# A change to a kernel

A Trainium2 kernel in raw Bass. Each change is traced through the code before it is run; then its result is given, and at the end why.

## The inputs

From the reference program:

~~~python
kernel_name = 'mk_decoder_preln_d1_seqx_r4_f9f6ab'
~~~

The reference program's inputs, by name, type and shape:

~~~text
x: float32 [8, 256, 256]
ctx_1024: float32 [8, 256, 256]
L0_attn_Wq: float32 [256, 256]
L0_attn_bq: float32 [256]
L0_attn_Wk: float32 [256, 256]
L0_attn_bk: float32 [256]
L0_attn_Wv: float32 [256, 256]
L0_attn_bv: float32 [256]
L0_attn_Wo: float32 [256, 256]
L0_attn_bo: float32 [256]
L0_xattn_Wq: float32 [256, 256]
L0_xattn_Wk: float32 [256, 256]
L0_xattn_Wv: float32 [256, 256]
L0_xattn_Wfc: float32 [256, 256]
L0_ffn_gamma: float32 [256]
L0_ffn_beta: float32 [256]
L0_ffn_Wg: float32 [8, 256]
L0_ffn_W1: float32 [8, 256, 1024]
L0_ffn_b1: float32 [8, 1024]
L0_ffn_W2: float32 [8, 1024, 256]
L0_ffn_b2: float32 [8, 256]
~~~

## The kernel

This version passes the check below. Parts that the changes do not touch are left out, as marked.

~~~python
import concourse.bass as bass
from concourse import mybir
from contextlib import ExitStack
NTOK = 2048
D = 256
F = 1024
E = 8
NI = 16
G = 256
NT = 23
NA = 2 * NT
NROW = NTOK + 128
CONSTS = {}
_at = 0
for _name, _n in (("ident", 128), ("lower", 128), ("ones", 128), ("block", 128), ("head", 8),
                  ("iotas", 128), ("iotaa", NA), ("tri", 64), ("thr", 8), ("tok1", 16),
                  ("iotae", 8), ("iotaem", 8), ("iotag", NT), ("m01", 2), ("spare", 1)):
    CONSTS[_name] = (_at, _at + _n)
    _at += _n
NCONST = _at
class Queue:
    def __init__(self, sem):
        self.sem = sem
        self.count = 0
        self.items = []
    def __call__(self, fn, *waits):
        self.count += 1
        self.items.append((fn, waits, (self.sem, 1)))
        return (self.sem, self.count)
    def dma(self, fn, slot, *waits):
        slot[1] += 16
        self.items.append((fn, waits, (slot[0], 16)))
        return (slot[0], slot[1])
    def wait(self, *waits):
        self.items.append((None, waits, None))
    def run(self, eng):
        met = []
        for fn, waits, inc in self.items:
            for sem, value in waits:
                if not any(s is sem and v >= value for s, v in met):
                    eng.wait_ge(sem, value)
                    met = [(s, v) for s, v in met if s is not sem] + [(sem, value)]
            if fn is not None:
                fn(eng).then_inc(*inc)
class Bank:
    def __init__(self, ap):
        self.ap = ap
        self.read = ()
def decoder_layer(nc, x, ctx_in, ctxT, aw, ab, awo, abo, xw, xwqT, xfc, ff, b1, b2, gb, wg, consts, out):
    fp32 = mybir.dt.float32
    f32r = mybir.dt.float32r
    fp16 = mybir.dt.float16
    bf16 = mybir.dt.bfloat16
    i32 = mybir.dt.int32
    ALU = mybir.AluOpType
    ACT = mybir.ActivationFunctionType
    X = mybir.AxisListType.X
    P = 128
    with ExitStack() as top:
        phase = ExitStack()
        top.enter_context(phase)
        def sem(name):
            return top.enter_context(nc.semaphore(name))
        def sb(name, shape, dt=fp32, where=top):
            return where.enter_context(nc.sbuf_tensor(name, shape, dt))
        pe, act, dve, pool, sp = (Queue(sem(n)) for n in ("s_pe", "s_act", "s_dve", "s_pool", "s_sp"))
        def slot(name):
            return [sem(name), 0]
        banks = [Bank(top.enter_context(nc.psum_tensor(f"bank{i}", [P, 512], fp32))) for i in range(8)]
        logits = banks[7]
        turn = [0]
        def bank():
            b = banks[turn[0] % 7]
            turn[0] += 1
            return b
        xn_d = nc.dram_tensor("xn_rows", [NTOK, D], fp32, kind="Internal").ap()
        cs = sb("cs", [P, NCONST])
        eps = sb("eps", [P, 4])
        xnT_sb = sb("gbT", [P, 2, 2])
        gamma = lambda j: xnT_sb[:, j, 0:1]
        beta = lambda j: xnT_sb[:, j, 1:2]
        idxg = sb("idxg", [P, NA], i32)
        idxs = sb("idxs", [P, NA], i32)
        gs = sb("gs", [P, NA])
        tei = sb("tei", [P, NT], i32)
        zero = sb("zero", [P, D])
        def const(name):
            a, b = CONSTS[name]
            return cs[:, a:b]
        ident = const("ident")
        def pa(name, shape, dt=fp32):
            return sb(name, shape, dt, phase)
        xin = pa("xin", [P, NI, D])
        cin = [pa(f"cin{k}", [P, 2, D]) for k in range(3)]
        cT = [pa(f"cT{k}", [P, 2, 256]) for k in range(3)]
        aw_f = pa("aw_f", [P, 2, 3 * D])
        aw_h = pa("aw_h", [P, 2, 3 * D], f32r)
        aw_l = pa("aw_l", [P, 2, 3 * D], f32r)
        xw_f = pa("xw_f", [P, 2, 3 * D])
        xk_h = pa("xk_h", [P, 2, 2 * D], f32r)
        xk_l = pa("xk_l", [P, 2, 2 * D], f32r)
        awo_f = pa("awo_f", [P, 2, D])
        xqT_f = pa("xqT_f", [P, 2, D])
        xfc_f = pa("xfc_f", [P, 2, D])
        wg_f = pa("wg_f", [P, 2, E])
        ab_f = pa("ab_f", [2, 4 * D])
        ab_t = pa("ab_t", [2, 4 * D])
        ab_h = pa("ab_h", [2, 4 * D], f32r)
        ab_r = pa("ab_r", [2, 4 * D], f32r)
        one_f = pa("one_f", [2, 256])
        one_r = pa("one_r", [2, 256], f32r)
        xln = [pa(f"xln{k}", [P, 2, D]) for k in range(2)]
        xT_h = [pa(f"xT_h{k}", [P, 2, 256], f32r) for k in range(2)]
        xT_l = [pa(f"xT_l{k}", [P, 2, 256], f32r) for k in range(2)]
        tq = pa("tq", [P, 512])
        tk = pa("tk", [P, 2, D])
        phq = [pa(f"phq{k}", [P, 2, 256]) for k in range(2)]
        phk = [pa(f"phk{k}", [P, 2, D]) for k in range(2)]
        va = [pa(f"va{k}", [P, 2, 2, 132]) for k in range(2)]
        kvb = [pa(f"kvb{k}", [P, 2, 136]) for k in range(2)]
        rn = pa("rn", [P, 2, 16])
        rn2 = pa("rn2", [P, 2, 16])
        at_s = [pa(f"at_s{k}", [P, 2, D]) for k in range(2)]
        aT = [pa(f"aT{k}", [P, 2, 256]) for k in range(2)]
        x1 = [pa(f"x1{k}", [P, 2, D]) for k in range(2)]
        xc = [pa(f"xc{k}", [P, 2, D]) for k in range(2)]
        x2l = [pa(f"x2l{k}", [P, 2, D]) for k in range(2)]
# ... lines 128 to 146 left out
        T = {}
        dc = [slot(f"d_c{k}") for k in range(3)]
        dct = [slot(f"d_ct{k}") for k in range(3)]
        def load_ctx(b):
            k = b % 3
            T["c", b] = sp.dma(lambda e: e.dma_start(cin[k][:, :, :],
                                                     ctx_in[b * 256:(b + 1) * 256, :].rearrange("(i p) d -> p i d", p=P)),
                               dc[k], *T.get(("cin_free", k), ()))
        def load_ctxT(b):
            k = b % 3
            T["ct", b] = sp.dma(lambda e: e.dma_start(cT[k][:, :, :],
                                                      ctxT[:, b * 256:(b + 1) * 256].rearrange("(j p) n -> p j n", p=P)),
                                dct[k], *T.get(("cTb_free", k), ()))
        def load_w(q, dst, src, name):
            return q.dma(lambda e: e.dma_start(dst[:, :, :], src.rearrange("(j p) n -> p j n", p=P)), slot(name))
        t_x = []
        def load_x(q):
            return q.dma(lambda e, b=len(t_x): e.dma_start(xin[:, 2 * b:2 * b + 2, :],
                                                           x[b * 256:(b + 1) * 256, :].rearrange("(i p) d -> p i d", p=P)),
                         slot(f"d_x{len(t_x)}"))
        t_x.append(load_x(sp))
        t_cs = act.dma(lambda e: e.dma_start(cs[:, 0:128], consts[:, 0:128]), slot("d_cs"))
        t_aw = load_w(sp, aw_f, aw, "d_aw")
        t_ab = act.dma(lambda e: e.dma_start(ab_f[:, :], ab.partition_broadcast(2)), slot("d_ab"))
        t_c2 = act.dma(lambda e: e.dma_start(cs[:, 128:NCONST], consts[:, 128:NCONST]), slot("d_cs2"))
        load_ctxT(0)
        t_xw = load_w(sp, xw_f, xw, "d_xw")
        t_x.append(load_x(sp))
        load_ctxT(1)
        t_wo = load_w(sp, awo_f, awo, "d_wo")
        t_fc = load_w(sp, xfc_f, xfc, "d_fc")
        load_ctx(0)
        t_xq = load_w(sp, xqT_f, xwqT, "d_xq")
        t_gb = sp.dma(lambda e: e.dma_start(xnT_sb[:, :, :], gb), slot("d_gb"))
        t_wg = load_w(sp, wg_f, wg, "d_wg")
        t_x.append(load_x(sp))
        load_ctx(1)
        t_x.append(load_x(sp))
        load_ctxT(2)
        load_ctx(2)
        for _ in range(4):
            t_x.append(load_x(sp))
        t_z = pool(lambda e: e.memset(zero[:, :], 0.0))
        t_ep = pool(lambda e: e.memset(eps[:, 0:1], -0.5))
        t_on = pool(lambda e: e.memset(one_f[:, :], 1.0))
        t_va = [pool(lambda e, k=k: e.memset(va[k][:, :, :, 128:129], 1.0)) for k in range(2)]
        pool(lambda e: e.memset(eps[:, 1:2], -1.0))
        t_m1 = pool(lambda e: e.memset(eps[:, 2:3], 1.0))
        t_sp = act.dma(lambda e: e.dma_start(out[NTOK:NROW, :], zero[:, :]), slot("d_sp"), t_z)
        one = dve(lambda e: e.tensor_copy(one_r[:, :], one_f[:, :]), t_on)
        def split(q_h, q_l, h, l, src, *w):
            th = q_h(lambda e: e.tensor_copy(h, src), *w)
            tl = q_l(lambda e: e.tensor_tensor(l, src, h.bitcast(fp32), ALU.subtract), th)
            return th, tl
        def norm1(b):
            k = b % 2
            for i in range(2):
                dve(lambda e, i=i: e.bn_stats(st[0][k][:, i, :], xin[:, 2 * b + i, :]), t_x[b])
            for i in range(2):
                t = dve(lambda e, i=i: e.bn_aggr(mv[0][k][:, i, :], st[0][k][:, i, :]), (dve.sem, dve.count - 1))
            t = pool(lambda e: e.tensor_scalar(rs[0][k][:, 0:2], mv[0][k][:, :, 1], 1e-5, None, ALU.add), t)
            t = pool(lambda e: e.tensor_tensor(rs[0][k][:, 2:4], rs[0][k][:, 0:2],
                                               eps[:, 0:1].to_broadcast([P, 2]), ALU.pow), t, t_ep)
            T["rs0", b] = t
        def norm1b(b):
            k = b % 2
            t = T["rs0", b]
            for i in range(2):
                t2 = dve(lambda e, i=i: e.tensor_scalar(xln[k][:, i, :], xin[:, 2 * b + i, :], mv[0][k][:, i, 0:1],
                                                        rs[0][k][:, 2 + i:3 + i], ALU.subtract, ALU.mult),
                         t, *T.get(("xln_free", k), ()))
            T["xln", b] = t2
        def split_act(q_l, h, l, src, *w):
            th = act(lambda e: e.activation(h, src, ACT.Copy), *w)
            tl = q_l(lambda e: e.tensor_tensor(l, src, h.bitcast(fp32), ALU.subtract), th)
            return th, tl
        norm1(0)
        t_awq = split_act(dve, aw_h[:, :, 0:D], aw_l[:, :, 0:D], aw_f[:, :, 0:D], t_aw)
        norm1b(0)
        t_awk = split_act(dve, aw_h[:, :, D:3 * D], aw_l[:, :, D:3 * D], aw_f[:, :, D:3 * D])
        def transposes(src, dst, ready, b):
            def go(e):
                for j in range(2):
                    for i in range(2):
                        last = e.transpose(dst.ap[:, j * 256 + i * 128:j * 256 + i * 128 + 128],
                                           src[:, i, j * 128:(j + 1) * 128], ident)
                return last
            return pe(go, ready, t_cs, *dst.read)
        def ctx_split(b):
            k = b % 2
            th, tl = split(dve, pool, cT_h[k][:, :, :], cT_l[k][:, :, :], cT[b % 3][:, :, :], T["ct", b],
                           *T.get(("cT_free", k), ()))
            T["cTb_free", b % 3] = (tl,)
            T["cT", b] = (th, tl)
        T["qm"] = []
        def bias_split():
            t = dve(lambda e: e.tensor_scalar(ab_f[:, 0:512], ab_f[:, 0:512], 1.0, None, ALU.add), t_ab)
            t = dve(lambda e: e.tensor_copy(ab_h[:, :], ab_f[:, :]), t)
            t = dve(lambda e: e.tensor_tensor(ab_f[:, :], ab_f[:, :], ab_h[:, :].bitcast(fp32), ALU.subtract), t)
            t_b = dve(lambda e: e.tensor_scalar(ab_t[:, :], ab_h[:, :].bitcast(fp32), const("m01")[0:2, 0:1], None, ALU.mult), t, t_c2)
            T["bias"] = dve(lambda e: e.scalar_tensor_tensor(ab_r[:, :], ab_f[:, :], const("m01")[0:2, 1:2], ab_t[:, :],
                                                          ALU.mult, ALU.add), t_b)
        def three(e, o, ah, al, bh, bl, terms, first, last):
            n = 3 * terms
            m = 0
            for t in range(terms):
                for a_, b_ in ((ah, bh), (ah, bl), (al, bh)):
                    r = e.matmul(o, a_(t), b_(t), start=first and m == 0, stop=last and m == n - 1)
                    m += 1
            return r
        def s0(b):
            k = b % 2
            bk = bank()
            t = transposes(xln[k], bk, T["xln", b], b)
            T["xln_free", k] = (t,)
            def post():
                th = act(lambda e: e.activation(xT_h[k][:, :, :], bk.ap[:, :], ACT.Copy), t, *T.get(("xT_free", k), ()))
                tl = dve(lambda e: e.tensor_tensor(xT_l[k][:, :, :], bk.ap[:, :].rearrange("p (j n) -> p j n", j=2),
                                                   xT_h[k][:, :, :].bitcast(fp32), ALU.subtract), th)
                bk.read = (th, tl)
                T["xT", b] = (th, tl)
            return [post]
        def s1q(b):
            k = b % 2
            bq = bank()
            def goq(e):
                for m in range(2):
                    o = bq.ap[:, m * 256:(m + 1) * 256]
                    c = slice(m * 128, (m + 1) * 128)
                    last = three(e, o, lambda t: aw_h[:, t, c], lambda t: aw_l[:, t, c],
                                 lambda t: xT_h[k][:, t, :], lambda t: xT_l[k][:, t, :], 2, m == 0, False)
                return last
            def goqb(e):
                for m in range(2):
                    last = e.matmul(bq.ap[:, m * 256:(m + 1) * 256], ab_r[:, m * 128:(m + 1) * 128], one_r[:, :],
                                    start=False, stop=m == 1)
                return last
            pe(goq, *t_awq, *T["xT", b], *bq.read)
            tq_ = pe(goqb, T["bias"], one)
            def part1():
                tm = dve(lambda e: e.tensor_scalar(tq[:, :], bq.ap[:, :], 1.0, None, ALU.min), tq_, *T.get("tq_free", ()))
                T["tq"] = act(lambda e: e.activation(tq[:, :], tq[:, :], ACT.Exp, bias=eps[:, 1:2]), tm, t_m1)
            def part2():
                td = dve(lambda e: e.tensor_tensor(phq[k][:, :, :].rearrange("p a n -> p (a n)"), tq[:, :], bq.ap[:, :], ALU.max),
                         T["tq"], *T.get(("phq_free", k), ()))
                bq.read = (td,)
                T["tq_free"] = (td,)
                T["phq", b] = td
            return [part1, part2]
        def s1k(b):
            k = b % 2
            bkv = [bank(), bank()]
            tkv = []
            for i in range(2):
                def gokv(e, i=i):
                    o = bkv[i].ap[:, :]
                    c = slice(i * 128, (i + 1) * 128)
                    e.matmul(o, one_r[:, 0:128], ab_r[:, 256:768], start=True, stop=False)
                    return three(e, o, lambda t: xT_h[k][:, t, c], lambda t: xT_l[k][:, t, c],
                                 lambda t: aw_h[:, t, 256:768], lambda t: aw_l[:, t, 256:768], 2, False, True)
                tkv.append(pe(gokv, *t_awk, *bkv[i].read))
            T["xT_free", k] = (tkv[1],)
            tv = []
            def part1():
                for i in range(2):
                    ta = act(lambda e, i=i: e.activation(tk[:, i, :], bkv[i].ap[:, 0:D], ACT.Relu, bias=eps[:, 2:3], scale=-1.0),
                             tkv[i], *T.get("tk_free", ()))
                    act(lambda e, i=i: e.activation(tk[:, i, :], tk[:, i, :], ACT.Exp, scale=-1.0), ta)
                    tv.append(act(lambda e, i=i: e.activation(va[k][:, i, :, 0:128],
                                                              bkv[i].ap[:, D:2 * D].rearrange("p (m n) -> p m n", m=2), ACT.Copy),
                                  *T.get(("va_free", k), ())))
            def part2():
                tks = []
                for i in range(2):
                    td = dve(lambda e, i=i: e.tensor_tensor(phk[k][:, i, :], tk[:, i, :], bkv[i].ap[:, 0:D], ALU.max),
                             tv[i], *T.get(("phk_free", k), ()))
                    bkv[i].read = (td,)
                    tks += [tv[i], td]
                T["tk_free"] = (td,)
                T["phk", b] = tks
            return [part1, part2]
        def s2(b):
            k = b % 2
            bk = bank()
            def go(e):
                for m in range(2):
                    for i in range(2):
                        last = e.matmul(bk.ap[:, m * 132:m * 132 + 129], phk[k][:, i, m * 128:(m + 1) * 128],
                                        va[k][:, i, m, 0:129], start=i == 0, stop=i == 1)
                return last
            t = pe(go, *T["phk", b], *t_va, *bk.read)
            T["phk_free", k] = T["va_free", k] = (t,)
            def post():
                fr = T.get(("kvb_free", k), ())
                ts = []
                for m in range(2):
                    ts.append(dve(lambda e, m=m: e.tensor_tensor(kvb[k][:, m, 0:128], bk.ap[:, m * 132:m * 132 + 128],
                                                                 const("block"), ALU.mult), t, t_c2, *fr))
                    ts.append(dve(lambda e, m=m: e.tensor_scalar(kvb[k][:, m, 128:136], const("head"),
                                                                 bk.ap[:, m * 132 + 128:m * 132 + 129], None, ALU.mult)))
                bk.read = (ts[-1],)
                T["kvb", b] = ts[-1]
            return [post]
        def s3(b):
# ... lines 351 to 353 left out
            for i in range(2):
                def go(e, i=i):
                    for m in range(2):
                        last = e.matmul(bn[i].ap[:, m * 136:(m + 1) * 136], phq[k][:, m, i * 128:(i + 1) * 128],
                                        kvb[k][:, m, :], start=True, stop=True)
                    return last
                tn.append(pe(go, T["phq", b], T["kvb", b], *bn[i].read))
            T["phq_free", k] = T["kvb_free", k] = (tn[1],)
            def post():
                for i in range(2):
                    v = bn[i].ap[:, 0:272].rearrange("p (m n) -> p m n", m=2)
                    t = dve(lambda e, i=i, v=v: e.tensor_scalar(rn[:, i, :].rearrange("p (m h) -> p m h", m=2), v[:, :, 128:136],
                                                           1e-6, None, ALU.add), tn[i])
                    t = dve(lambda e, i=i: e.reciprocal(rn2[:, i, :], rn[:, i, :]), t)
                    for m in range(2):
# ... lines 369 to 374 left out
                T["at", b] = t2
            return [post]
        def s4(b):
            k = b % 2
            bk = bank()
            t = transposes(at_s[k], bk, T["at", b], b)
            T["at_free", k] = (t,)
            def post():
                ta = act(lambda e: e.activation(aT[k][:, :, :], bk.ap[:, :], ACT.Copy), t, *T.get(("aT_free", k), ()))
                bk.read = (ta,)
                T["aT", b] = ta
            return [post]
        def s5(b):
            k = b % 2
            bk = bank()
            def go(e):
                for i in range(2):
                    o = bk.ap[:, i * 256:(i + 1) * 256]
                    e.matmul(o, one_r[:, 0:128], ab_r[:, 768:1024], start=True, stop=False)
                    for j in range(2):
                        last = e.matmul(o, aT[k][:, j, i * 128:(i + 1) * 128], awo_f[:, j, :], start=False, stop=j == 1)
                return last
            t = pe(go, T["aT", b], t_wo, *bk.read)
            T["aT_free", k] = (t,)
            def post():
                td = dve(lambda e: e.tensor_tensor(x1[k][:, :, :], xin[:, 2 * b:2 * b + 2, :],
                                                   bk.ap[:, :].rearrange("p (i n) -> p i n", i=2), ALU.add),
                         t, *T.get(("x1_free", k), ()))
                bk.read = (td,)
                for i in range(2):
                    dve(lambda e, i=i: e.bn_stats(st[1][k][:, i, :], x1[k][:, i, :]), td)
                for i in range(2):
                    ts = dve(lambda e, i=i: e.bn_aggr(mv[1][k][:, i, :], st[1][k][:, i, :]), (dve.sem, dve.count - 1))
                ts = pool(lambda e: e.tensor_scalar(rs[1][k][:, 0:2], mv[1][k][:, :, 1], 1e-5, None, ALU.add), ts)
                ts = pool(lambda e: e.tensor_tensor(rs[1][k][:, 2:4], rs[1][k][:, 0:2],
                                                    eps[:, 0:1].to_broadcast([P, 2]), ALU.pow), ts)
                T["rs1", b] = ts
            def part2():
                for i in range(2):
                    t2 = dve(lambda e, i=i: e.tensor_scalar(x2l[k][:, i, :], x1[k][:, i, :], mv[1][k][:, i, 0:1],
                                                            rs[1][k][:, 2 + i:3 + i], ALU.subtract, ALU.mult),
                             T["rs1", b], *T.get(("x2l_free", k), ()))
                T["x2l", b] = t2
                tp = pool(lambda e: e.tensor_tensor(xc[k][:, :, :], x1[k][:, :, :], cin[b % 3][:, :, :], ALU.add),
                          t2, T["c", b], *T.get(("xc_free", k), ()))
                T["xc", b] = tp
                T["cin_free", b % 3] = (tp,)
                T["x1_free", k] = (t2, tp)
            return [post, None, part2]
        def s6(b):
            k = b % 2
            bk = bank()
            t = transposes(x2l[k], bk, T["x2l", b], b)
            T["x2l_free", k] = (t,)
            def post():
                th = act(lambda e: e.activation(x2T_h[k][:, :, :], bk.ap[:, :], ACT.Copy), t, *T.get(("x2T_free", k), ()))
                tl = dve(lambda e: e.tensor_tensor(x2T_l[k][:, :, :], bk.ap[:, :].rearrange("p (j n) -> p j n", j=2),
                                                   x2T_h[k][:, :, :].bitcast(fp32), ALU.subtract), th)
                bk.read = (th, tl)
                T["x2T", b] = (th, tl)
            return [post]
        def c1(b):
# ... lines 437 to 439 left out
            for i in range(2):
                def go(e, i=i):
                    c = slice(i * 128, (i + 1) * 128)
                    return three(e, bs[i].ap[:, :], lambda t: cT_h[k][:, t, c], lambda t: cT_l[k][:, t, c],
                                 lambda t: xk_h[:, t, :], lambda t: xk_l[:, t, :], 2, True, True)
                tc.append(pe(go, *T["cT", b], *T["xk"], *bs[i].read))
            T["cT_free", k] = (tc[1],)
            def post():
                r = rs[2][k]
                tv = []
                for i in range(2):
                    ta = act(lambda e, i=i: e.activation(junk[:, :], bs[i].ap[:, 0:D], ACT.Square, accum_out=r[:, i:i + 1]),
                             tc[i], *T.get("junk", ()))
                    T["junk"] = (ta,)
                    tv.append(act(lambda e, i=i: e.activation(vsb[k][:, i, :], bs[i].ap[:, D:2 * D], ACT.Copy),
                                  *T.get(("vsb_free", k), ())))
                t = pool(lambda e: e.tensor_scalar(r[:, 2:4], r[:, 0:2], 1e-24, None, ALU.max), tv[1])
                t = pool(lambda e: e.tensor_tensor(r[:, 4:6], r[:, 2:4], eps[:, 0:1].to_broadcast([P, 2]), ALU.pow), t)
                T["rs2", b] = (t, *tv)
            def part2():
                r = rs[2][k]
                t, *tv = T["rs2", b]
                for i in range(2):
                    td = dve(lambda e, i=i: e.scalar_tensor_tensor(wkv[k][:, i, :], bs[i].ap[:, 0:D], r[:, 4 + i:5 + i],
                                                                   vsb[k][:, i, :], ALU.mult, ALU.mult),
                             t, tv[i], *T.get(("wkv_free", k), ()))
                    bs[i].read = (tv[i], td)
                T["vsb_free", k] = (td,)
                T["wkv", b] = td
            return [post, None, part2]
        def c2(b):
            k = b % 2
            bk = bank()
            def go(e):
                for m in range(2):
                    for i in range(2):
                        last = e.matmul(bk.ap[:, m:m + 1], wkv[k][:, i, m * 128:(m + 1) * 128],
                                        const("ones")[:, 0:1], start=i == 0, stop=i == 1)
                return last
            t = pe(go, T["wkv", b], *bk.read)
            T["wkv_free", k] = (t,)
            def post():
                td = dve(lambda e: e.tensor_copy(kvc[:, k, :], bk.ap[:, 0:2]), t)
                bk.read = (td,)
                for m in range(2):
                    t2 = dve(lambda e, m=m: e.tensor_scalar(fcs[k][:, m, :], xfc_f[:, m, :], kvc[:, k, m:m + 1], None, ALU.mult),
                             td, t_fc, *T.get(("fcs_free", k), ()))
                T["fcs", b] = t2
            return [post]
        def c3(b):
            k = b % 2
            bk = bank()
            def go(e):
                for m in range(2):
                    for j in range(2):
                        last = e.matmul(bk.ap[:, m * 256:(m + 1) * 256], xqT_f[:, j, m * 128:(m + 1) * 128],
                                        fcs[k][:, j, :], start=j == 0, stop=j == 1)
                return last
            t = pe(go, T["fcs", b], t_xq, *bk.read)
            T["fcs_free", k] = (t,)
            def post():
                v = bk.ap[:, :].rearrange("p (j n) -> p j n", j=2)
                th = act(lambda e: e.activation(qm_h[k][:, :, D:2 * D], v, ACT.Copy), t, *T.get(("qm_free", k), ()))
                tl = dve(lambda e: e.tensor_tensor(qm_l[k][:, :, D:2 * D], v, qm_h[k][:, :, D:2 * D].bitcast(fp32),
                                                   ALU.subtract), th)
                bk.read = (th, tl)
                T["m", b] = (th, tl)
            return [post]
        dbase = [slot("d_b0"), slot("d_b1")]
        dxn = [slot("d_n0"), slot("d_n1")]
        def s7(b):
            k = b % 2
            bs = [bank(), bank()]
            tc = []
            for i in range(2):
                def go(e, i=i):
                    c = slice(i * 128, (i + 1) * 128)
                    return three(e, bs[i].ap[:, :], lambda t: x2T_h[k][:, t, c], lambda t: x2T_l[k][:, t, c],
                                 lambda t: qm_h[k][:, t, :], lambda t: qm_l[k][:, t, :], 2, True, True)
                tc.append(pe(go, *T["x2T", b], *T["m", b], *T["qm"], *bs[i].read))
            T["x2T_free", k] = T["qm_free", k] = (tc[1],)
            def post():
                r = rs[3][k]
                for i in range(2):
                    ta = act(lambda e, i=i: e.activation(junk[:, :], bs[i].ap[:, 0:D], ACT.Square, accum_out=r[:, i:i + 1]),
                             tc[i], *T.get("junk", ()))
                    T["junk"] = (ta,)
                t = pool(lambda e: e.tensor_scalar(r[:, 2:4], r[:, 0:2], 1e-24, None, ALU.max), ta)
                t = pool(lambda e: e.tensor_tensor(r[:, 4:6], r[:, 2:4], eps[:, 0:1].to_broadcast([P, 2]), ALU.pow), t)
                T["rs3", b] = t
            def part2():
                r = rs[3][k]
                t = T["rs3", b]
                for i in range(2):
                    td = dve(lambda e, i=i: e.scalar_tensor_tensor(x2[k][:, i, :], bs[i].ap[:, D:2 * D], r[:, 4 + i:5 + i],
                                                                   xc[k][:, i, :], ALU.mult, ALU.add),
                             t, T["xc", b], *T.get(("x2_free", k), ()))
                    bs[i].read = (td,)
                T["xc_free", k] = (td,)
                for i in range(2):
                    dve(lambda e, i=i: e.bn_stats(st[2][k][:, i, :], x2[k][:, i, :]), (dve.sem, dve.count - 1))
                for i in range(2):
                    ts = dve(lambda e, i=i: e.bn_aggr(mv[2][k][:, i, :], st[2][k][:, i, :]), (dve.sem, dve.count - 1))
                r4 = rs[4][k]
                var = mv[2][k][:, :, 1]
                ts = pool(lambda e: e.tensor_scalar(r4[:, 0:2], var, 1e-5, None, ALU.add), ts)
                ts = pool(lambda e: e.tensor_tensor(r4[:, 2:4], r4[:, 0:2], eps[:, 0:1].to_broadcast([P, 2]), ALU.pow), ts)
                tr = pool(lambda e: e.tensor_tensor(r4[:, 4:6], r4[:, 2:4], r4[:, 2:4], ALU.mult), ts)
                ts = pool(lambda e: e.tensor_tensor(r4[:, 4:6], r4[:, 4:6], var, ALU.mult), tr)
                ts = pool(lambda e: e.tensor_scalar(r4[:, 4:6], r4[:, 4:6], 1e-5, None, ALU.add), ts)
                ts = pool(lambda e: e.tensor_tensor(r4[:, 6:8], r4[:, 4:6], eps[:, 0:1].to_broadcast([P, 2]), ALU.pow), ts)
                T["rs4", b] = (tr, ts)
# ... lines 552 to 578 left out
            def post():
                for j in range(2):
                    ta = act(lambda e, j=j: e.activation(xnT[k][:, j, :], bk.ap[:, j * 256:(j + 1) * 256], ACT.Identity,
                                                         bias=beta(j), scale=gamma(j)),
                             t, t_gb, *T.get(("xnT_free", k), ()))
                bk.read = (ta,)
                T["xnT", b] = ta
            return [post]
        def s9(b):
            k = b % 2
            def go(e):
                for i in range(2):
                    for j in range(2):
                        c = (2 * b + i) * 8
                        last = e.matmul(logits.ap[:, c:c + 8], xnT[k][:, j, i * 128:(i + 1) * 128], wg_f[:, j, :],
                                        start=j == 0, stop=j == 1)
                return last
            T["lg", b] = pe(go, T["xnT", b], t_wg)
            T["xnT_free", k] = (T["lg", b],)
            return []
        after = []
        def do(stage, b):
            new = stage(b) if 0 <= b < 8 else []
            for parts in after:
                part = parts.pop(0)
                if part is not None:
                    part()
            after[:] = [parts for parts in after if parts]
            if new:
                after.append(new)
# ... lines 609 to 651 left out
        M = sb("M", [P, 2, NI, E])
# ... lines 653 to 681 left out
        def v(fn, *w):
            return dve(fn, (dve.sem, dve.count), *w)
        def bc(ap, n):
            return ap.unsqueeze(2).to_broadcast([P, ap.shape[1], n])
        def rep(ap, n):
            return ap.unsqueeze(1).to_broadcast([P, n, ap.shape[1]])
# ... lines 688 to 692 left out
        L = logits.ap[:, 0:128].rearrange("p (i c) -> p i c", c=E)
# ... lines 694 to 696 left out
        def onehot(src, top_, dst):
            v(lambda e: e.tensor_tensor(w1[:, :, :], src, bc(top_, E), ALU.is_equal))
            v(lambda e: e.scalar_tensor_tensor(w1[:, :, :], w1[:, :, :], -8.0, rep(const("iotae"), NI), ALU.mult, ALU.add))
            v(lambda e: e.tensor_reduce(id1[:, :], w1[:, :, :], X, ALU.min))
            return v(lambda e: e.tensor_tensor(dst, rep(const("iotaem"), NI), bc(id1[:, :], E), ALU.is_equal))
# ... lines 702 to 709 left out
        def gorank(e):
            o = br.ap[:, 0:136].rearrange("p (i c) -> p i c", c=E)
            e.matmul(o, lowb[:, 0:128], Mb[:, :, :], start=True, stop=False)
            for i in range(NI):
                last = e.matmul(o[:, i + 1:NI + 1, :], lowb[:, 128:256],
                                Mb[:, i, :].unsqueeze(1).to_broadcast([P, NI - i, E]), start=False, stop=i == NI - 1)
            return last
# ... lines 717 to 727 left out
        br.read = (tpos,)
# ... lines 729 to 740 left out
        def goinv(e):
            for n in range(32):
                last = e.matmul(bi.ap[:, 0:NA], ohB[:, n, :], mvt[:, n, :], start=n == 0, stop=n == 31)
            return last
# ... lines 745 to 747 left out
        def gates():
# ... lines 749 to 762 left out
            return t_is, tm
        def gates_end(tm):
            bg = bank()
            def go(e):
                for n in range(32):
                    last = e.matmul(bg.ap[:, 0:2 * NA], ohB[:, n, :], mvv[:, n, :, :].rearrange("p a n -> p (a n)"),
                                    start=n == 0, stop=n == 31)
                return last
            t = pe(go, tm, *bg.read)
            v(lambda e: e.tensor_copy(vs[:, :, :], bg.ap[:, 0:2 * NA].rearrange("p (a n) -> p a n", a=2)), t)
            bg.read = ((dve.sem, dve.count),)
            return v(lambda e: e.scalar_tensor_tensor(gs[:, :], vs[:, 1, :], 1.0 / 2048.0, vs[:, 0, :], ALU.mult, ALU.add))
# ... lines 775 to 795 left out
        U = {}
        regs = {}
        def load_w1(g):
            k = g % 2
            def go(e):
                regs[g] = e.value_load(tei[0:1, g:g + 1], min_val=0, max_val=E - 1)
                return e.dma_start(w1r[k][:, :], ff[bass.ds(regs[g], 1), :, 0:2048].rearrange("a p n -> (a p) n"))
            U["w1r", g] = sp.dma(go, dw1[k], t_te, *(ended if g < 2 else ()), *U.get(("w1r_free", k), ()))
            U["bs", g] = sp.dma(lambda e: e.dma_start(bs_[g % 3][:, :],
                                                      ff[bass.ds(regs[g], 1), :, 4096:4104 + D].rearrange("a p n -> (a p) n")),
                                dbs[g % 3], *U.get(("bs_free", g % 3), ()))
        def load_w2(g):
            k = g % 2
            U["w2r", g] = sp.dma(lambda e: e.dma_start(w2r[k][:, :],
                                                       ff[bass.ds(regs[g], 1), :, 2048:4096].rearrange("a p n -> (a p) n")),
                                 dw2[k], *U.get(("w2r_free", k), ()))
        def gather(g):
            k = g % 3
            U["xg", g] = []
            for i in range(2):
                U["xg", g].append(pool.dma(lambda e, i=i: e.indirect_dma_start(
                    out=xg[k][:, i, :], out_offset=None, in_=xn_d[:, :],
                    in_offset=bass.IndirectOffsetOnAxis(ap=idxg[:, 2 * g + i:2 * g + i + 1], axis=0)),
                    dg[2 * k + i], t_ig, *(ended if g < 3 else ()), *U.get(("xg_free", k), ())))
        def split_w(which, g, part):
            raw, h, l = (w1r, w1h, w1l) if which == "w1" else (w2r, w2h, w2l)
            k = g % 2
            c = slice(part * 1024, part * 1024 + 1024)
            th = act(lambda e: e.activation(h[k][:, c], raw[k][:, c], ACT.Copy), U[which + "r", g], *U.get((which + "_free", k), ()))
            tl = dve(lambda e: e.tensor_tensor(l[k][:, c], raw[k][:, c], h[k][:, c].bitcast(fp32), ALU.subtract), th)
            U[which, g, part] = (th, tl)
            U[which + "r_free", k] = (tl,)
        def xpose(g):
            k = g % 2
            bk = bank()
            def go(e):
                for j in range(2):
                    for i in range(2):
                        last = e.transpose(bk.ap[:, j * 256 + i * 128:j * 256 + i * 128 + 128],
                                           xg[g % 3][:, i, j * 128:(j + 1) * 128], ident)
                return last
            t = pe(go, *U["xg", g], *bk.read)
            U["xg_free", g % 3] = (t,)
            for j in range(2):
                ta = act(lambda e, j=j: e.activation(xf[:, j, :], bk.ap[:, j * 256:(j + 1) * 256], ACT.Identity,
                                                     bias=beta(j), scale=gamma(j)), t, *U.get("xf_free", ()))
            bk.read = (ta,)
            th = dve(lambda e: e.tensor_copy(xh[k][:, :, :], xf[:, :, :]), ta, *U.get(("x_free", k), ()))
# ... lines 844 to 846 left out
        def layer1(g, q):
# ... lines 848 to 850 left out
            def go(e):
                for m in range(2):
                    c = slice((2 * q + m) * 128, (2 * q + m + 1) * 128)
                    last = three(e, bk.ap[:, m * 256:(m + 1) * 256], lambda t: w(w1h)[:, t, c], lambda t: w(w1l)[:, t, c],
                                 lambda t: xh[k][:, t, :], lambda t: xl[k][:, t, :], 2, True, True)
                return last
            t = pe(go, *U["w1", g, 0], *U["w1", g, 1], *U["x", g], *bk.read)
            for m in range(2):
                j = 2 * q + m
                ta = act(lambda e, j=j, m=m: e.activation(hf[:, j, :], bk.ap[:, m * 256:(m + 1) * 256],
                                                          ACT.Gelu_apprx_tanh, bias=bs_[g % 3][:, j:j + 1]),
                         t, U["bs", g], *U.get(("hf_free", q // 2), ()))
            bk.read = (ta,)
            if q % 2:
                s = slice(4 * (q // 2), 4 * (q // 2) + 4)
                th = act(lambda e, s=s: e.activation(hh[k][:, s, :], hf[:, s, :], ACT.Copy), ta, *U.get(("h_free", k), ()))
                tl = dve(lambda e, s=s: e.tensor_tensor(hl[k][:, s, :], hf[:, s, :], hh[k][:, s, :].bitcast(fp32),
                                                        ALU.subtract), th)
# ... lines 869 to 872 left out
        def layer2(g, i):
# ... lines 874 to 876 left out
            def go(e):
                c = slice(i * 128, (i + 1) * 128)
                return three(e, bk.ap[:, 0:D], lambda t: hh[k][:, t, c], lambda t: hl[k][:, t, c],
                             lambda t: w(w2h)[:, t, :], lambda t: w(w2l)[:, t, :], 8, True, True)
            t = pe(go, *U["w2", g, 0], *U["w2", g, 1], *U["h", g, 0], *U["h", g, 1], *bk.read)
            td = dve(lambda e: e.tensor_tensor(ya[:, i, :], bk.ap[:, 0:D], bs_[g % 3][:, 8:8 + D], ALU.add),
                     t, *U.get(("ya_free", i), ()))
            bk.read = (td,)
            ty = dve(lambda e: e.tensor_scalar(yb[k][:, i, :], ya[:, i, :], gs[:, 2 * g + i:2 * g + i + 1], None, ALU.mult),
                     td, *U.get(("yb_free", k, i), ()))
            U["ya_free", i] = (ty,)
            before = U.get("scattered", ())
            ts = pool.dma(lambda e: e.indirect_dma_start(
                out=out[:, :], out_offset=bass.IndirectOffsetOnAxis(ap=idxs[:, 2 * g + i:2 * g + i + 1], axis=0),
                in_=yb[k][:, i, :], in_offset=None, compute_op=ALU.add), ds, ty, t_is, t_gs, *before)
            U["scattered"] = (ts,)
            U["yb_free", k, i] = (ts,)
            if i == 1:
                U["w2_free", k] = U["h_free", k] = (t,)
                U["bs_free", g % 3] = (td,)
        load_w1(0)
        load_w2(0)
# ... lines 899 to 928 left out
        block = top.enter_context(nc.Block())
        block.sync(sp.run)
        block.scalar(act.run)
        block.vector(dve.run)
        block.gpsimd(pool.run)
        block.tensor(pe.run)
def _consts():
    import numpy as np
    p = np.arange(128)
    c = np.zeros((128, NCONST), np.float32)
    def put(name, v):
        a, b = CONSTS[name]
        c[:, a:b] = v
    put("ident", np.eye(128))
    put("lower", p[:, None] < p[None, :])
    put("ones", 1.0)
    put("block", p[:, None] // 16 == p[None, :] // 16)
    put("head", p[:, None] // 16 == np.arange(8)[None, :])
    put("iotas", p[None, :])
    put("iotaa", np.arange(NA)[None, :])
    put("tri", (np.arange(8)[:, None] > np.arange(8)[None, :]).reshape(1, 64))
    put("thr", G * np.arange(8)[None, :])
    put("tok1", p[:, None] + 128 * np.arange(16)[None, :] + 1)
    put("iotae", np.arange(8)[None, :])
    put("iotaem", np.arange(8)[None, :] - 8)
    put("iotag", np.arange(NT)[None, :])
    put("m01", p[:, None] == np.arange(2)[None, :])
    put("spare", NTOK + 1 + p[:, None])
    return c
def kernel(**inputs):
    import numpy as np
    import concourse.bacc as bacc
    from concourse import mybir as mb
    from concourse.bass_utils import run_bass_kernel_spmd as run
    a = {k: np.asarray(v) for k, v in inputs.items()}
    ctx = a["ctx_1024"].reshape(NTOK, D)
    p = "L0_attn_"
    q = "L0_xattn_"
    f = "L0_ffn_"
    w1 = a[f + "W1"].reshape(E, 2, 128, F).transpose(0, 2, 1, 3).reshape(E, 128, 2048)
    w2 = a[f + "W2"].reshape(E, 8, 128, D).transpose(0, 2, 1, 3).reshape(E, 128, 2048)
    b1 = a[f + "b1"].reshape(E, 8, 128).transpose(0, 2, 1)
    gb = np.stack([a[f + "gamma"].reshape(2, 128).T, a[f + "beta"].reshape(2, 128).T], axis=2)
    arrays = {
        "x_": a["x"].reshape(NTOK, D),
        "ctx_": ctx,
        "ctxT_": ctx.T,
        "aw_": np.concatenate([a[p + "Wq"].T, a[p + "Wk"].T, a[p + "Wv"].T], axis=1),
        "ab_": np.concatenate([a[p + "bq"], a[p + "bk"], a[p + "bv"], a[p + "bo"]]),
        "awo_": a[p + "Wo"].T,
        "abo_": a[p + "bo"],
        "xw_": np.concatenate([a[q + "Wq"], a[q + "Wk"], a[q + "Wv"]], axis=1),
        "xwqT_": a[q + "Wq"].T,
        "xfc_": a[q + "Wfc"],
        "ff_": np.concatenate([w1, w2, b1, np.broadcast_to(a[f + "b2"][:, None, :], (E, 128, D))], axis=2),
        "b1_": a[f + "b1"],
        "b2_": a[f + "b2"],
        "gb_": gb,
        "wg_": a[f + "Wg"].T,
        "consts_": _consts(),
    }
    arrays = {k: np.ascontiguousarray(v) for k, v in arrays.items()}
    nc = bacc.Bacc("TRN2", target_bir_lowering=False, num_devices=1)
    args = [nc.dram_tensor(k, v.shape, mb.dt.from_np(v.dtype), kind="ExternalInput").ap() for k, v in arrays.items()]
    args.append(nc.dram_tensor("y_", (NROW, D), mb.dt.float32, kind="ExternalOutput").ap())
    decoder_layer(nc, *args)
    r = run(nc, [arrays], core_ids=[0])
    return r.results[0]["y_"][:NTOK].reshape(8, 256, D)
~~~

## The check

Each version is built for the chip and then run in the instruction-level simulator with its race detector on. The run must end, and the outputs must be finite and agree with the reference within bounds. A version can fail by a data race, a semaphore race, a deadlock, NaN or inf, wrong values, a read of memory that it has not written, or a refusal by the build. The simulator fills memory that was never written with NaN and refuses most reads of bytes that still belong to an earlier tile.

## Change 1, to the kernel above

~~~diff
--- before.py
+++ after.py
@@ -46,7 +46,7 @@
     def __init__(self, ap):
         self.ap = ap
         self.read = ()
-def decoder_layer(nc, x, ctx_in, ctxT, aw, ab, awo, abo, xw, xwqT, xfc, ff, b1, b2, gb, wg, consts, out):
+def decoder_layer(nc, x, ctx_in, ctxT, aw, ab, awo, xw, xwqT, xfc, ff, gb, wg, consts, out):
     fp32 = mybir.dt.float32
     f32r = mybir.dt.float32r
     fp16 = mybir.dt.float16
@@ -76,7 +76,8 @@
         xn_d = nc.dram_tensor("xn_rows", [NTOK, D], fp32, kind="Internal").ap()
         cs = sb("cs", [P, NCONST])
         eps = sb("eps", [P, 4])
-        xnT_sb = sb("gbT", [P, 2, 2])
+        xnT_sb = sb("gbT", [P, 2, 3])
+        bq1 = sb("bq1", [P, 2])
         gamma = lambda j: xnT_sb[:, j, 0:1]
         beta = lambda j: xnT_sb[:, j, 1:2]
         idxg = sb("idxg", [P, NA], i32)
@@ -103,10 +104,10 @@
         xqT_f = pa("xqT_f", [P, 2, D])
         xfc_f = pa("xfc_f", [P, 2, D])
         wg_f = pa("wg_f", [P, 2, E])
-        ab_f = pa("ab_f", [2, 4 * D])
-        ab_t = pa("ab_t", [2, 4 * D])
-        ab_h = pa("ab_h", [2, 4 * D], f32r)
-        ab_r = pa("ab_r", [2, 4 * D], f32r)
+        ab_f = pa("ab_f", [2, 3 * D])
+        ab_t = pa("ab_t", [2, 3 * D])
+        ab_h = pa("ab_h", [2, 3 * D], f32r)
+        ab_r = pa("ab_r", [2, 3 * D], f32r)
         one_f = pa("one_f", [2, 256])
         one_r = pa("one_r", [2, 256], f32r)
         xln = [pa(f"xln{k}", [P, 2, D]) for k in range(2)]
@@ -167,6 +168,7 @@
         t_x.append(load_x(sp))
         t_cs = act.dma(lambda e: e.dma_start(cs[:, 0:128], consts[:, 0:128]), slot("d_cs"))
         t_aw = load_w(sp, aw_f, aw, "d_aw")
+        t_gb = act.dma(lambda e: e.dma_start(xnT_sb[:, :, :], gb), slot("d_gb"))
         t_ab = act.dma(lambda e: e.dma_start(ab_f[:, :], ab.partition_broadcast(2)), slot("d_ab"))
         t_c2 = act.dma(lambda e: e.dma_start(cs[:, 128:NCONST], consts[:, 128:NCONST]), slot("d_cs2"))
         load_ctxT(0)
@@ -177,7 +179,6 @@
         t_fc = load_w(sp, xfc_f, xfc, "d_fc")
         load_ctx(0)
         t_xq = load_w(sp, xqT_f, xwqT, "d_xq")
-        t_gb = sp.dma(lambda e: e.dma_start(xnT_sb[:, :, :], gb), slot("d_gb"))
         t_wg = load_w(sp, wg_f, wg, "d_wg")
         t_x.append(load_x(sp))
         load_ctx(1)
@@ -192,6 +193,7 @@
         t_va = [pool(lambda e, k=k: e.memset(va[k][:, :, :, 128:129], 1.0)) for k in range(2)]
         pool(lambda e: e.memset(eps[:, 1:2], -1.0))
         t_m1 = pool(lambda e: e.memset(eps[:, 2:3], 1.0))
+        t_bq1 = pool(lambda e: e.tensor_scalar(bq1[:, :], xnT_sb[:, :, 2], 1.0, None, ALU.add), t_gb)
         t_sp = act.dma(lambda e: e.dma_start(out[NTOK:NROW, :], zero[:, :]), slot("d_sp"), t_z)
         one = dve(lambda e: e.tensor_copy(one_r[:, :], one_f[:, :]), t_on)
         def split(q_h, q_l, h, l, src, *w):
@@ -240,7 +242,7 @@
             T["cT", b] = (th, tl)
         T["qm"] = []
         def bias_split():
-            t = dve(lambda e: e.tensor_scalar(ab_f[:, 0:512], ab_f[:, 0:512], 1.0, None, ALU.add), t_ab)
+            t = dve(lambda e: e.tensor_scalar(ab_f[:, 0:256], ab_f[:, 0:256], 1.0, None, ALU.add), t_ab)
             t = dve(lambda e: e.tensor_copy(ab_h[:, :], ab_f[:, :]), t)
             t = dve(lambda e: e.tensor_tensor(ab_f[:, :], ab_f[:, :], ab_h[:, :].bitcast(fp32), ALU.subtract), t)
             t_b = dve(lambda e: e.tensor_scalar(ab_t[:, :], ab_h[:, :].bitcast(fp32), const("m01")[0:2, 0:1], None, ALU.mult), t, t_c2)
@@ -274,21 +276,21 @@
                     o = bq.ap[:, m * 256:(m + 1) * 256]
                     c = slice(m * 128, (m + 1) * 128)
                     last = three(e, o, lambda t: aw_h[:, t, c], lambda t: aw_l[:, t, c],
-                                 lambda t: xT_h[k][:, t, :], lambda t: xT_l[k][:, t, :], 2, m == 0, False)
+                                 lambda t: xT_h[k][:, t, :], lambda t: xT_l[k][:, t, :], 2, True, True)
                 return last
-            def goqb(e):
+            tq_ = pe(goq, *t_awq, *T["xT", b], *bq.read)
+            def part1():
                 for m in range(2):
-                    last = e.matmul(bq.ap[:, m * 256:(m + 1) * 256], ab_r[:, m * 128:(m + 1) * 128], one_r[:, :],
-                                    start=False, stop=m == 1)
-                return last
-            pe(goq, *t_awq, *T["xT", b], *bq.read)
-            tq_ = pe(goqb, T["bias"], one)
-            def part1():
-                tm = dve(lambda e: e.tensor_scalar(tq[:, :], bq.ap[:, :], 1.0, None, ALU.min), tq_, *T.get("tq_free", ()))
+                    c = slice(m * 256, (m + 1) * 256)
+                    tm = dve(lambda e, m=m, c=c: e.tensor_scalar(tq[:, c], bq.ap[:, c], bq1[:, m:m + 1], 1.0, ALU.add, ALU.min),
+                             tq_, t_bq1, *T.get("tq_free", ()))
                 T["tq"] = act(lambda e: e.activation(tq[:, :], tq[:, :], ACT.Exp, bias=eps[:, 1:2]), tm, t_m1)
             def part2():
-                td = dve(lambda e: e.tensor_tensor(phq[k][:, :, :].rearrange("p a n -> p (a n)"), tq[:, :], bq.ap[:, :], ALU.max),
-                         T["tq"], *T.get(("phq_free", k), ()))
+                for m in range(2):
+                    c = slice(m * 256, (m + 1) * 256)
+                    td = dve(lambda e, m=m, c=c: e.scalar_tensor_tensor(phq[k][:, m, :], bq.ap[:, c], bq1[:, m:m + 1], tq[:, c],
+                                                                        ALU.add, ALU.max),
+                             T["tq"], *T.get(("phq_free", k), ()))
                 bq.read = (td,)
                 T["tq_free"] = (td,)
                 T["phq", b] = td
@@ -301,10 +303,10 @@
                 def gokv(e, i=i):
                     o = bkv[i].ap[:, :]
                     c = slice(i * 128, (i + 1) * 128)
-                    e.matmul(o, one_r[:, 0:128], ab_r[:, 256:768], start=True, stop=False)
+                    e.matmul(o, one_r[:, 0:128], ab_r[:, 0:512], start=True, stop=False)
                     return three(e, o, lambda t: xT_h[k][:, t, c], lambda t: xT_l[k][:, t, c],
                                  lambda t: aw_h[:, t, 256:768], lambda t: aw_l[:, t, 256:768], 2, False, True)
-                tkv.append(pe(gokv, *t_awk, *bkv[i].read))
+                tkv.append(pe(gokv, T["bias"], one, *t_awk, *bkv[i].read))
             T["xT_free", k] = (tkv[1],)
             tv = []
             def part1():
@@ -390,7 +392,7 @@
             def go(e):
                 for i in range(2):
                     o = bk.ap[:, i * 256:(i + 1) * 256]
-                    e.matmul(o, one_r[:, 0:128], ab_r[:, 768:1024], start=True, stop=False)
+                    e.matmul(o, one_r[:, 0:128], ab_r[:, 512:768], start=True, stop=False)
                     for j in range(2):
                         last = e.matmul(o, aT[k][:, j, i * 128:(i + 1) * 128], awo_f[:, j, :], start=False, stop=j == 1)
                 return last
@@ -968,21 +970,18 @@
     w1 = a[f + "W1"].reshape(E, 2, 128, F).transpose(0, 2, 1, 3).reshape(E, 128, 2048)
     w2 = a[f + "W2"].reshape(E, 8, 128, D).transpose(0, 2, 1, 3).reshape(E, 128, 2048)
     b1 = a[f + "b1"].reshape(E, 8, 128).transpose(0, 2, 1)
-    gb = np.stack([a[f + "gamma"].reshape(2, 128).T, a[f + "beta"].reshape(2, 128).T], axis=2)
+    gb = np.stack([a[f + "gamma"].reshape(2, 128).T, a[f + "beta"].reshape(2, 128).T, a[p + "bq"].reshape(2, 128).T], axis=2)
     arrays = {
         "x_": a["x"].reshape(NTOK, D),
         "ctx_": ctx,
         "ctxT_": ctx.T,
         "aw_": np.concatenate([a[p + "Wq"].T, a[p + "Wk"].T, a[p + "Wv"].T], axis=1),
-        "ab_": np.concatenate([a[p + "bq"], a[p + "bk"], a[p + "bv"], a[p + "bo"]]),
+        "ab_": np.concatenate([a[p + "bk"], a[p + "bv"], a[p + "bo"]]),
         "awo_": a[p + "Wo"].T,
-        "abo_": a[p + "bo"],
         "xw_": np.concatenate([a[q + "Wq"], a[q + "Wk"], a[q + "Wv"]], axis=1),
         "xwqT_": a[q + "Wq"].T,
         "xfc_": a[q + "Wfc"],
         "ff_": np.concatenate([w1, w2, b1, np.broadcast_to(a[f + "b2"][:, None, :], (E, 128, D))], axis=2),
-        "b1_": a[f + "b1"],
-        "b2_": a[f + "b2"],
         "gb_": gb,
         "wg_": a[f + "Wg"].T,
         "consts_": _consts(),
~~~

### Trace

1. Hunks in order.
   - Signature: `abo`, `b1`, `b2` go.
   - `xnT_sb` grows from `[P, 2, 2]` to `[P, 2, 3]`, and `bq1` `[P, 2]` is new.
   - `ab_f`, `ab_t`, `ab_h`, `ab_r` shrink from 1024 to 768 columns.
   - `t_gb` moves from the sp queue to the act queue, earlier, on the same slot `d_gb`.
   - A pool `tensor_scalar` writes `bq1` (`t_bq1`).
   - `bias_split` adds 1 to columns 0:256 instead of 0:512.
   - `s1q` drops `goqb`, closes each group, and adds the bias in two DVE ops per part.
   - `s1k` reads `ab_r[:, 0:512]` and gains the waits `T["bias"], one`.
   - `s5` reads `ab_r[:, 512:768]`.
   - On the host, `gb` gains `bq`, `ab_` loses it, and three arrays go.

2. Argument binding. Do the arrays still match by position? The dict order is x, ctx, ctxT, aw, ab, awo, xw, xwqT, xfc, ff, gb, wg, consts, and then `y_`. The new signature reads x, ctx_in, ctxT, aw, ab, awo, xw, xwqT, xfc, ff, gb, wg, consts, out, which is 14 against 14. The printed body uses none of `abo`, `b1`, `b2`; the FFN biases come through `ff` columns 4096:4104+D. Some lines are left out, and nothing printed suggests a use there.

3. Layout of `gb`. `np.stack` of three (128, 2) arrays on axis 2 gives (128, 2, 3), equal to the tile shape. Element [p, j, 2] is bq[j*128+p]. Gamma stays at index 0 and beta at 1, so `xnT_sb[:, j, 0:1]` and `1:2` still name the right bytes. In `s1q`, bank half m has output partition p = channel m*128+p, from `aw_h[:, t, c]` with c = m*128..m*128+127. The scalar `bq1[:, m:m + 1]` is therefore the right per-partition value, and it applies to all 256 token columns of the half.

4. Who writes `bq1` before its first read? The pool op reads `xnT_sb[:, :, 2]`, two elements with step 3, and waits `t_gb` = (d_gb, 16). That is the full count of one DMA, so the data has landed. `t_gb` is assigned before the line of `t_bq1`, so the Python name exists. The DVE op in part1 waits `t_bq1`. Part2 does not name it, but it is later on the DVE queue, and the queue already waited. `Queue.run` skips a wait only when an equal or higher value of that same semaphore has been met, so an earlier wait on `T["rs0", 0]` also covers it. GpSimd touches only SBUF here.

5. Could the moved DMA deadlock? The act queue begins with `t_cs` and then `t_gb`, neither with waits. Pool stops at `t_bq1` until the DMA lands; before it are memsets only. After it come the `norm1(0)` pool ops, on which DVE waits. The act queue reaches `t_gb` without any wait on pool, and its first pool-dependent item, `t_sp` with `t_z`, comes after and waits on an earlier memset. No cycle forms. The cost is only a possible delay.

6. Readers of gamma and beta. The `post` after `s7` waits `t_gb` on act before its Identity activations, as printed. `xpose` is on the same act queue afterwards. The wait is on a semaphore value, so the issuing queue does not matter.

7. PSUM groups in `s1q`. `three(..., 2, True, True)` issues 6 matmuls for m=0, with start on the first and stop on the sixth. Then m=1 starts in the same bank. Does the second start destroy m=0? The Trainium skill's PSUM page says the first-matmul flag clears written bits over the bank and not the data, and m=0 receives no more matmuls. Previously half 0 needed a later bias add, hence the `m == 0` start; with `goqb` removed that need is gone. For m=1, matmul one overwrites columns 256:512 and sets the bits, and the remaining five accumulate. The values are right.

8. Waits lost with `goqb`: `T["bias"]` and `one`. The remaining PE readers of `ab_r` and `one_r` are `gokv` and `s5`. `gokv` now names both waits. `s5(b)` depends on `T["aT", b]`, which runs back through s4, s3, `T["kvb", b]`, s2 and `T["phk", b]` to s1k(b), so PE has passed those waits. Does `T["bias"]` exist when `s1k(0)` is called? The calling loop is left out. The old `s1k` had no bias wait and read `ab_r`, so its safety rested on an earlier `s1q(0)`, which evaluated `T["bias"]`. That order makes the key present.

9. Did PE use the old wait for `t_c2`? `c2` reads `const("ones")` and, apart from `*bk.read`, waits only `T["wkv", b]`. That is a DVE op; DVE executes `bias_split`, whose `t_b` waits `t_c2`. With `bias_split` ahead of `s1q(0)` in the program, and `wkv(0)` issued in part2 of c1, two `do` calls after its stage, the ordering goes through the strict DVE queue. The exact place of `c1(0)` is left out. Should `bias_split` come later on DVE than `wkv(0)`, the old code would have rested on PE's `s1q(0)` wait; the new code has it in `s1k(0)`. This remains a small residue.

10. Bias columns. `ab_` is now bk 0:256, bv 256:512, bo 512:768. Adding 1 to 0:256 makes bk+1. `gokv` adds 0:512 onto an output whose first 256 columns are K and next 256 are V, from `aw_h[:, t, 256:768]`. `s5` adds bo from 512:768, 256 columns onto a 256-wide output. `partition_broadcast(2)` of 768 values fits `[2, 768]`. The split ops use full slices.

11. Formula. part1 gives min(q + bq + 1, 1), then Exp with bias -1 gives exp(min(q', 0)). part2 gives max(q + (bq+1), tq). For q' = 2: tq = 1 and the result is 3. For q' = -1: tq = e^-1 and max(0, 0.368) = 0.368. This is the old function.

12. Operand legality. part1 `tensor_scalar` has one PSUM input, an fp32 pointer scalar and an immediate. part2 `scalar_tensor_tensor` has PSUM in0 and SBUF `tq` as in1, so only one tensor comes from PSUM. The argument order matches the `wkv` op. The output `phq[k][:, m, :]` is `[P, 256]`, as are `bq.ap[:, c]` and `tq[:, c]`. All start at partition 0.

13. Races on `tq`. For b=0, two DVE writes (0:256 and 256:512) have counts n+1 and n+2. `tm` holds n+2, which the second op raises after the first on a strict FIFO engine, so the ACT Exp over 512 columns sees both. part2 waits `T["tq"]`. `td` is the second op's count, and `T["tq_free"]`, `T["phq", 0]` and `bq.read` all use it, covering both readers. For b=1, part1 waits `tq_free` before overwriting. For b=2, `phq[0]` is rewritten after `("phq_free", 0)` on both ops. A middle or last block (b=7, k=1) repeats this. Lambdas bind m and c by default arguments, so late binding does no harm.

14. Bank reuse. The `bq` bank goes to a new user seven `bank()` calls later, whose PE op waits `*...read`. The list object is read at call time; part2 must have run by then. The number of `bank()` calls and parts is unchanged, so the rotation is the same.

15. Space. Four tiles lose 1024 bytes each, while `gbT` gains 8 and `bq1` 8 before padding. The total shrinks.

16. Weighing. No certain fault was found. The riskiest new access is the DVE read of `bq1`, closed by `tq_, t_bq1` in part1, with pool's own wait on `t_gb`. Next is the PE read of `ab_r` in `gokv`, closed by `pe(gokv, T["bias"], one, ...)`. The residue is the unseen calling order and any unseen use of a removed parameter. The forecast is a pass.

Verdict before the run: it passes the check (chance of passing: 92 in 100).

### Result

The version passed the check.

## Why change 1 passed

A near version read memory that it had not written, or went out of bounds:

~~~text
RuntimeError: Attempt to read data for sbuf tensor ab_r (id: 35) accessed memory that's uninitialized
~~~

From that version to this one:

~~~diff
--- before.py
+++ after.py
@@ -307,5 +307,5 @@
                     return three(e, o, lambda t: xT_h[k][:, t, c], lambda t: xT_l[k][:, t, c],
                                  lambda t: aw_h[:, t, 256:768], lambda t: aw_l[:, t, 256:768], 2, False, True)
-                tkv.append(pe(gokv, *t_awk, *bkv[i].read))
+                tkv.append(pe(gokv, T["bias"], one, *t_awk, *bkv[i].read))
             T["xT_free", k] = (tkv[1],)
             tv = []
~~~

The easiest break was the removal of `tq_ = pe(goqb, T["bias"], one)`. PE runs its queue in order, so in the kernel before the change that wait stood ahead of `gokv`, whose own call, `pe(gokv, *t_awk, *bkv[i].read)`, named neither semaphore value. `gokv` begins with `e.matmul(o, one_r[:, 0:128], ab_r[:, 256:768], ...)` there, and with `ab_r[:, 0:512]` here.

Once `goqb` is gone, neither `t_awk` nor `bkv[i].read` implies the last DVE op of `bias_split`, the one that writes `ab_r`. The line that keeps the change right is `tkv.append(pe(gokv, T["bias"], one, *t_awk, *bkv[i].read))`. The later reader in `s5` comes after it through `T["aT", b]`.

The near version differs in that line alone, and its run stopped with a read of `ab_r` that was uninitialized. The message names the tensor but not the reader. The reader is likely the first `gokv` matmul, since PE reached it before DVE had written the bias rows. The deciding rule comes from the code: every wait that goes with a removed block must be restated, or implied by another wait, for the later readers that relied on it.

The new DVE use of `bq1` is covered by `t_bq1`, whose Pool op waits for `t_gb`.

The trace in hindsight. The forecast was right. Step 8 decided it: it listed the two waits lost with `goqb` and closed them at `gokv` and `s5`. Step 9 is false in one count: "two `do` calls after its stage". The list `[post, None, part2]` is appended at the end of its own `do` call, and one part is popped per later call, so part2 runs three calls after. Steps 2, 8, 9 and 14 rested partly on left-out lines: uses of removed parameters, the call order, the place of `c1(0)`, and part2 having run before bank reuse. The result settles the doubts about removed names and about the `T["bias"]` key. It also shows that the order behind `c2` and the bank reuse drew no report in the simulator. A chip was not run.

To carry over. When a block on an in-order PE queue is removed, list the waits it carried and find every later reader on that queue that relied on them, here `ab_r` in `gokv` and `s5`. Check that the first such reader now names those waits itself, or is behind a wait that implies them.
